# A change to a kernel

A Trainium2 kernel in raw Bass. Each change is traced through the code before it is run; then its result is given, and at the end why.

## The inputs

From the reference program:

~~~python
kernel_name = 'mk_recurrent_d2_jaxref_r8_5a699d'
~~~

The reference program's inputs, by name, type and shape:

~~~text
L0_attn_x: float32 [1, 1024, 256]
L0_attn_wq: float32 [256, 256]
L0_attn_wk: float32 [256, 64]
L0_attn_wv: float32 [256, 64]
L0_attn_wo: float32 [256, 256]
L0_ffn_gate: float32 [256, 32]
L0_ffn_gate_up_proj: float32 [32, 256, 192]
L0_ffn_down_proj: float32 [32, 96, 256]
L1_attn_W_qkv: float32 [256, 8192]
L1_attn_W_z: float32 [256, 4096]
L1_attn_W_b: float32 [256, 32]
L1_attn_W_a: float32 [256, 32]
L1_attn_conv_w: float32 [8192, 4]
L1_attn_dt_bias: float32 [32]
L1_attn_A_log: float32 [32]
L1_attn_norm_w: float32 [128]
L1_attn_W_out: float32 [4096, 256]
L1_ffn_Wr: float32 [256, 8]
L1_ffn_Wg: float32 [8, 256, 176]
L1_ffn_Wu: float32 [8, 256, 176]
L1_ffn_Wd: float32 [8, 176, 256]
~~~

## The kernel

This version passes the check below. Parts that the changes do not touch are left out, as marked.

~~~python
from contextlib import ExitStack
import numpy as np
import concourse.bass as bass
from concourse import mybir
ALU = mybir.AluOpType
ACT = mybir.ActivationFunctionType
AX = mybir.AxisListType
F32 = mybir.dt.float32
BF16 = mybir.dt.bfloat16
I32 = mybir.dt.int32
U32 = mybir.dt.uint32
P = 128
T, D = 1024, 256
NC = T // P
KT = D // P
# ... lines 16 to 27 left out
LEVELS = 7
# ... lines 29 to 37 left out
class Chain:
    def __init__(self, eng, sem, base=0):
        self.eng, self.sem, self.base, self.n = eng, sem, base, 0
# ... lines 41 to 43 left out
    def wait(self):
        self.eng.wait_ge(self.sem, self.base + self.n)
# ... lines 46 to 65 left out
def pool_expert_rows(nc, step, sel, width, experts):
    for part in range(3):
        ap = sel[ESEL * part:ESEL * part + ESEL, :]
        step.link(nc.gpsimd.affine_select(out=ap, in_=ap, compare_op=ALU.is_ge, fill=0.0, base=0,
                                          pattern=[[1, experts * width]], channel_multiplier=-width))
        step.link(nc.gpsimd.affine_select(out=ap, in_=ap, compare_op=ALU.is_ge, fill=0.0, base=width - 1,
                                          pattern=[[-1, experts * width]], channel_multiplier=width))
def dve_route(dve, step, logits, n_exp, k, rev, w, b, s_logit, s_exp, w3b, w3f):
# ... lines 74 to 76 left out
    def col(ap):
        return ap[:, :].unsqueeze(2).broadcast_to(all_e)
# ... lines 79 to 85 left out
    for n in range(k):
        step.link(dve.tensor_reduce(r1[:, :], left[:, :, 0:n_exp], AX.X, ALU.max))
        step.link(dve.tensor_tensor(pick[:, :, 0:n_exp], left[:, :, 0:n_exp], col(r1), ALU.is_equal))
        step.link(dve.tensor_tensor(pick[:, :, 0:n_exp], pick[:, :, 0:n_exp],
                                    rev[:, 0:n_exp].unsqueeze(1).broadcast_to(all_e), ALU.mult))
# ... lines 91 to 99 left out
    for part in range(3):
        at = slice(ESEL * part, ESEL * part + n_exp)
# ... lines 102 to 105 left out
def build(nc, x, w_attn, w_o, gate0, gu0, down0, w_conv, w_tap, w_z, w_out, w_ba, dt_bias, a_log, norm_w,
          router1, gu1, down1, out):
    with ExitStack() as ctx:
# ... lines 109 to 111 left out
        m.ps = ctx.enter_context(nc.psum_tensor("ps", [P, 8, HALF], F32))
# ... lines 113 to 121 left out
        m.upto = sb("upto", [P, P])
        m.after = sb("after", [P, P])
# ... lines 124 to 164 left out
        m.eg = sb("decays", [P, 3, NV + 2, NC])
# ... lines 166 to 170 left out
def load_stacks(sp, m, group):
    heads = slice(REP * HD * group, REP * HD * (group + 1))
    keys = slice(HD * group, HD * (group + 1))
# ... lines 174 to 184 left out
def stage_inputs(nc, m, x, w_attn, w_o, gate0, down0):
    with ExitStack() as ctx:
        def sb(name, shape, dt=F32):
            return ctx.enter_context(nc.sbuf_tensor(name, shape, dt))
        def sem(name):
            return ctx.enter_context(nc.semaphore(name))
        ps = m.ps
# ... lines 192 to 231 left out
        def split_of(n):
            rows = P if n < 2 else NKC
            banks = slice(4 + 2 * n, 6 + 2 * n) if n < 2 else slice(0, 2)
# ... lines 235 to 259 left out
        def _(pool):
            step = Chain(pool, s_pool)
            g = nc.gpsimd
            def select(ap, op, base, pattern, cm, fill):
                step.link(g.affine_select(out=ap, in_=ap, compare_op=op, fill=fill, base=base,
# ... lines 265 to 278 left out
            step(g.iota(irev[:], pattern=[[-1, E0]], base=E0, channel_multiplier=0))
            step(g.iota(icst[:, E_OF], pattern=[[1, E0]], base=0, channel_multiplier=0))
            step(g.iota(icst[:, E_NEXT], pattern=[[P, E0]], base=P, channel_multiplier=0))
            step(g.iota(icst[:, E_SHIFT], pattern=[[-P, E0]], base=P * (E0 - 1), channel_multiplier=0))
            step(g.iota(icst[:, E_THR], pattern=[[P, E0]], base=P, channel_multiplier=0))
            step(g.iota(icst[:, E_BASE], pattern=[[P, E0]], base=0, channel_multiplier=0))
            step(g.memset(m.upto[:], 1.0))
# ... lines 286 to 295 left out
            select(m.upto[:], ALU.is_ge, 0, [[1, P]], -1, 0.0)
            step(g.tensor_copy(uptob[:], m.upto[:]))
# ... lines 298 to 303 left out
            pool.sem_inc(s_const, 1)
# ... lines 305 to 307 left out
        def _(dve):
# ... lines 309 to 335 left out
            step.link(dve.tensor_tensor(hot[:], ixf[:].unsqueeze(3).broadcast_to(four),
                                        fcst[:, E_OF].unsqueeze(1).unsqueeze(1).broadcast_to(four), ALU.is_equal))
# ... lines 338 to 341 left out
            step(dve.tensor_tensor(m.wsel[:], m.wsel[:], wsum[:].unsqueeze(2).broadcast_to([P, NC, TOP0]), ALU.mult))
# ... lines 343 to 349 left out
            step(dve.tensor_tensor(ge[:], slots, fcst[:, E_NEXT].unsqueeze(1).broadcast_to(all_e), ALU.is_gt))
# ... lines 351 to 354 left out
            step.link(dve.tensor_tensor(ge[:], ge[:], dm[:].unsqueeze(1).broadcast_to(all_e), ALU.mult))
            step.link(dve.tensor_tensor(sl[:], ge[:], slots, ALU.add))
            step.link(dve.tensor_tensor(hot[:], hot[:], sl[:].unsqueeze(2).broadcast_to(four), ALU.mult))
# ... lines 358 to 362 left out
        def _(pe):
# ... lines 364 to 398 left out
            pe.matmul(ps[:, 0, 0:NC * E0], onesb[0:E0, :], base_e[:].unsqueeze(1).broadcast_to([E0, NC, E0]),
# ... lines 400 to 422 left out
def stage_maxima_and_moe0(nc, m, gu0):
# ... lines 424 to 427 left out
    with ExitStack() as ctx:
        def sb(name, shape, dt=F32):
            return ctx.enter_context(nc.sbuf_tensor(name, shape, dt))
        def sem(name):
            return ctx.enter_context(nc.semaphore(name))
        ps = m.ps
# ... lines 434 to 448 left out
        s_t, s_xt, s_gu, s_th = sem("turned"), sem("turned_copied"), sem("gate_up_made"), sem("tanh_made")
# ... lines 450 to 465 left out
        def _(sp):
            def load_rows(g, b):
                sp.dma_start(xg[:, b], m.slots_x[bass.ds(g * HALF, HALF), :].rearrange("(t p) d -> p t d", p=P)).then_inc(s_xg[b], 16)
# ... lines 469 to 473 left out
            def load_weights_of(j, g, b):
                experts = [sp.value_load(m.table[0:1, bass.ds(j * 2 * G0 + b * G0 + t, 1)], min_val=0, max_val=E0 - 1) for t in range(G0)]
                for t, e in enumerate(experts):
                    sp.dma_start(wg[:, b].rearrange("p k w g f -> p (k w) g f")[:, :, t, :],
                                 gu0.rearrange("i p (a g f) -> i g p a f", g=G0, f=F0)[bass.ds(e // G0, 1), bass.ds(e % G0, 1)]
                                 .rearrange("i g p a f -> (i g p) a f")).then_inc(s_wg[b], 16)
                sp.wait_ge(s_d, g * 2 - 2)
                for t, e in enumerate(experts):
                    sp.dma_start(wd[:, b, t, :], m.down_rows[bass.ds(e, 1)].rearrange("g f d -> (g f) d")).then_inc(s_wd[b], 16)
            def store_outputs(g, b):
                sp.dma_start(m.slots_y[bass.ds(g * HALF, HALF), :].rearrange("(t p) d -> p t d", p=P), ys[:, b]).then_inc(m.s_ystored[b], 16)
# ... lines 485 to 521 left out
        def _(pool):
# ... lines 523 to 525 left out
            for c in range(NC):
                for n in range(TOP0):
                    g.indirect_dma_start(m.slots_x, bass.IndirectOffsetOnAxis(ap=m.slot[:, c, n:n + 1], axis=0),
# ... lines 529 to 535 left out
            for n in range(2):
                s = 1 << (FIRST + n)
                ap = m.lmask[:, n, :].rearrange("p (b s) -> p b s", s=s)
                step.link(g.affine_select(out=ap, in_=ap, compare_op=ALU.is_ge, fill=0.0, base=-s,
                                          pattern=[[-2 * s, P // (2 * s)], [0, s]], channel_multiplier=1))
                step.link(g.affine_select(out=ap, in_=ap, compare_op=ALU.is_ge, fill=0.0, base=2 * s - 1,
                                          pattern=[[2 * s, P // (2 * s)], [0, s]], channel_multiplier=-1))
        @block.tensor
        def _(pe):
            done = 0
            def scores(upto):
                nonlocal done
                for n in range(done, upto):
# ... lines 549 to 557 left out
                    if op == 0:
                        for h in range(REP):
                            score(b, h * P, h, 0, 0, P, h == 0)
                        mm = pe.matmul(ps[:, b, :], m.future[:], m.identb[:].unsqueeze(1).broadcast_to([P, REP, P]), start=False, stop=True)
                    elif op == 1:
                        for h in range(REP):
                            score(b + h // 2, (h % 2) * 2 * P, h, 1, 0, 2 * P, h % 2 == 0)
                        for q in range(2):
                            mm = pe.matmul(ps[:, b + q, :].rearrange("p (h n) -> p h n", h=2)[:, :, P:], m.future[:],
                                           m.identb[:].unsqueeze(1).broadcast_to([P, 2, P]), start=False, stop=True)
# ... lines 568 to 580 left out
                done = max(done, upto)
            def turn(g, h):
                if h == 0:
                    pe.wait_ge(s_xg[g % 2], 16 * (g // 2 + 1))
                if turn_count(g, h):
                    pe.wait_ge(s_xt, turn_count(g, h))
# ... lines 587 to 590 left out
            def turn_m(late, h, count):
                nh = NH - REP * EARLY if late else REP * EARLY
                pe.wait_ge(s_m3, 1 + late)
                pe.wait_ge(s_xt, count)
# ... lines 595 to 597 left out
            def gate_up(g, which, half):
                if which == 0 and half == 0:
                    pe.wait_ge(s_wg[g % 2], weights_in(g))
                    pe.wait_ge(s_xt, turn_count(g, 1) + 1)
                    if g:
                        pe.wait_ge(s_gs, g)
                for t in (2 * half, 2 * half + 1):
# ... lines 605 to 607 left out
                if half == 1:
# ... lines 609 to 652 left out
        def _(act):
            def copy_turned(g, h):
# ... lines 655 to 657 left out
                nc.scalar.copy(xgT[:, g % 2, :, 2 * h * P:2 * (h + 1) * P], ps[:, 0, :].rearrange("p (k n) -> p k n", k=KT)).then_inc(s_xt, 1)
            def copy_m(late, h, count):
                act.wait_ge(s_t, count + 1)
                rows = 3 * (NH - REP * EARLY) if late else 3 * REP * EARLY
                nc.scalar.copy(mT[late][:, h * HALF:(h + 1) * HALF], ps[0:rows, 0, :]).then_inc(s_xt, 1)
# ... lines 663 to 669 left out
            for g in range(STEPS):
# ... lines 671 to 682 left out
                if g == M_STEP:
                    for h in range(2):
                        copy_m(0, h, turn_count(g + 1, 1) + 1 + h)
                    act.wait_ge(s_xt, turn_count(g + 1, 1) + 3)
# ... lines 687 to 695 left out
            act.wait_ge(s_xt, 2 * STEPS + 4)
            act.dma_start(m.scratch_m[1], mT[1][:]).then_inc(m.s_mst, 16)
        @block.vector
        def _(dve):
# ... lines 700 to 717 left out
            def split_m(late):
# ... lines 719 to 729 left out
                dve.sem_inc(s_m3, 1)
# ... lines 731 to 757 left out
def stage_attention(nc, m):
    with ExitStack() as ctx:
        def sb(name, shape, dt=F32):
            return ctx.enter_context(nc.sbuf_tensor(name, shape, dt))
        def sem(name):
            return ctx.enter_context(nc.semaphore(name))
        ps = m.ps
# ... lines 765 to 774 left out
        s_ot, s_inv, s_yn, s_yt, s_yT, s_s, s_dve = (sem("o_transposed"), sem("inv_made"), sem("y_normed"), sem("y_transposed"),
# ... lines 776 to 784 left out
        def _(pool):
            for b in range(2):
                pool.wait_ge(m.s_ystored[b], 16 * STEPS // 2)
            for c in range(NC):
                if c > 1:
                    pool.wait_ge(s_mix, c - 1)
                for n in range(TOP0):
                    nc.gpsimd.indirect_dma_start(got[:, c % 2, n, :], None, m.slots_y,
                                                 bass.IndirectOffsetOnAxis(ap=m.slot[:, c, n:n + 1], axis=0)).then_inc(s_got[c % 2], 16)
        @block.tensor
        def _(pe):
            def group(i):
                def pv(kt):
# ... lines 798 to 801 left out
                    for half in range(2):
                        lo = max(kt * P, half * HALF)
                        hi = (half + 1) * HALF
                        if lo >= hi:
                            continue
                        for h in range(REP):
                            mm = pe.matmul(ps[32 * h:32 * h + 32, 6 + half, lo - half * HALF:HALF], vst[:, kt, :],
                                           pr[:, kt % 2, h, lo - kt * P:hi - kt * P], start=kt == 0, stop=kt == 4 * half + 3)
                    mm.then_inc(s_pv, 1)
                for kt in range(NC):
                    cols = T - kt * P
                    for h in range(REP):
# ... lines 814 to 817 left out
                        while done < cols:
                            w = min(HALF, cols - done)
                            mm = pe.matmul(ps[:, b0 + done // HALF, 0:w], m.kst[:, bass.ds(i, 1), kt * P:(kt + 1) * P],
                                           m.qst[:, bass.ds(i * REP + h, 1), kt * P + done:kt * P + done + w],
# ... lines 822 to 829 left out
            pe.sem_inc(s_pv, 2)
# ... lines 831 to 843 left out
            def turn_y(n):
# ... lines 845 to 850 left out
                mm.then_inc(s_yt, 1)
# ... lines 852 to 870 left out
        def _(act):
            act.sem_inc(s_pr, 3)
# ... lines 873 to 885 left out
            for n in range(NC // 2):
                act.wait_ge(s_yt, n + 1)
# ... lines 888 to 890 left out
        def _(dve):
            step = Chain(dve, s_dve)
            dve.sem_inc(s_o, 1)
# ... lines 894 to 906 left out
            def normalise(c):
# ... lines 908 to 910 left out
                dve.tensor_tensor(w_yn[:, c, :].rearrange("p (h d) -> p h d", d=HD), src[:, :, 0:HD],
                                  inv[:, c, :].unsqueeze(2).broadcast_to([P, NH, HD]), ALU.mult).then_inc(s_yn, 1)
            def mix(n):
                pair = slice(2 * n, 2 * n + 2)
# ... lines 915 to 935 left out
DOUBLINGS = [(lv, e) for lv in range(FIRST, LEVELS) for e in range(2)]
ND = len(DOUBLINGS)
NT = ND - 2
LO, HI = slice(0, P // 2), slice(P // 2, P)
# ... lines 940 to 944 left out
def stage_l1(nc, m, router1, w_ba, dt_bias, a_log, norm_w, w_tap, gu1, down1, w_conv, w_z, w_out, out):
    with ExitStack() as ctx:
        def sb(name, shape, dt=F32):
            return ctx.enter_context(nc.sbuf_tensor(name, shape, dt))
        def sem(name):
            return ctx.enter_context(nc.semaphore(name))
        ps = m.ps
# ... lines 952 to 968 left out
        knat = sb("k_nat", [P, NC, P])
        ke = sb("k_nat_decayed", [P, 2, NC, P])
        vnat = sb("v_nat", [P, 2, NC, P])
        gm_q = sb("gmask_Q", [P, 2, NC, P])
        e_p = sb("decay_P", [P, 2, NC, P])
        ua = sb("att_U", [P, 2, NC, 2, P])
# ... lines 975 to 989 left out
        xs = sb("X", [P, 2, NC, P // 2])
        st = sb("S", [P, 2, P])
# ... lines 992 to 1001 left out
        tanh_moe = xs[:].rearrange("p e c n -> p (e c n)")
        xs32 = xs[:, :, 0:NC // 2, :].rearrange("p e c (q n) -> p e (c q) n", q=2)
        gm_room = gm_q[:].rearrange("p e c n -> p (e c n)")
        qd = gm_room[:, 0:NC * P].rearrange("p (e c n) -> p e c n", e=2, c=NC)
# ... lines 1006 to 1011 left out
        ep_room = e_p[:].rearrange("p e c n -> p (e c n)")
        ke_room = ke[:].rearrange("p e c n -> p (e c n)")
        ua_room = ua[:].rearrange("p e c a i -> p (e c a i)")
# ... lines 1015 to 1040 left out
        s_ab, s_eab, s_g, s_gc, s_eg = (sem("ab_shifted"), sem("ab_exped"), sem("g_made"), sem("g_summed"),
                                        sem("decays_made"))
        s_tp = sem("taps_halved")
        s_wgu, s_wd = [[sem(f"moe_{name}_in_{b}") for b in range(2)] for name in ("gate_up", "down")]
        s_gp, s_up, s_row = sem("gate_made"), sem("up_made"), sem("weight_row_made")
        s_th, s_gs, s_hu, s_h = sem("tanh_made"), sem("gate_silu_made"), sem("hidden_unscaled"), sem("hidden_made")
        s_dn, s_yc = sem("down_made"), sem("moe_outputs_copied")
        s_wc, s_wz, s_wo, s_egr = sem("w_conv_in"), sem("w_z_in"), sem("w_out_in"), sem("decay_rows_in")
        s_xin = sem("x_in")
        s_pj, s_raw, s_conv, s_tc, s_cvd = (sem("projected"), sem("raw_copied"), sem("convolved"), sem("conv_tanh"),
                                            sem("conv_done"))
        s_taps, s_dconv, s_rn, s_irk, s_a1 = (sem("taps_staged"), sem("tap_added"), sem("rsqrts_made"), sem("norms_made"),
                                              sem("a1_made"))
        s_kqt, s_kn, s_acc = sem("kq_transposed"), sem("k_nat_made"), sem("squares_summed")
        s_kqe, s_ke, s_hm, s_etot = (sem("kq_decayed_made"), sem("k_nat_decayed_made"),
                                            sem("a1_spreads_made"), sem("etot_staged"))
        s_gm, s_d, s_e, s_kk, s_u = sem("gmask_made"), sem("D_made"), sem("E_made"), sem("kk_made"), sem("U_made")
        s_u32, s_um, s_uc, s_rk, s_ch = sem("U32_copied"), sem("U32_masked"), sem("U16_made"), sem("rows_spread"), sem("chain")
        s_p0, s_p1 = sem("P_spread_0"), sem("P_spread_1")
# ... lines 1060 to 1065 stand in the diff
        s_zp, s_tz, s_zs, s_oz, s_var, s_rr, s_og = (sem("z_made"), sem("z_tanh"), sem("z_silu"), sem("oz_made"),
                                                     sem("o_var_made"), sem("o_rsqrt_made"), sem("og_made"))
        s_tm, s_gated, s_mixed, s_out = sem("moe_tanh"), sem("moe_gated"), sem("outputs_mixed"), sem("out_stored")
        s_dve, s_init, s_passed = sem("dve_steps"), sem("constants_made"), sem("waits_passed")
        block = ctx.enter_context(nc.Block())
        def sc(name, e, c):
            return scal[:, NAMES[name], e, c:c + 1]
        def place(lv, c, h):
            j, hi = c // 2, int(h is HI)
            if lv == FIRST:
                return h, c, 0, c, 0, c
            return (LO, HI)[c % 2], 2 * j + hi, hi, j, c % 2, j
        def halves(e):
            turned = ps[:, 2 + e, :].rearrange("p (j h n) -> p j h n", h=2, n=64)
            return [(h, odd, turned[(LO, HI)[odd], :, int(h is HI), :]) for h in (HI, LO) for odd in range(2)]
        def base(lv, e):
            return (e, (4, 0)[e], (4, 1)[e])[lv - FIRST]
        def chunks(ap):
            return ap.rearrange("p c i -> p (c i)")
# ... lines 1085 to 1095 left out
        def _(sp):
            def decay_rows(pair):
                sp.dma_start(egr[:].rearrange("p e t -> p (e t)"), pair.rearrange("h t -> (h t)").unsqueeze(0).broadcast_to([P, 2 * T])
# ... lines 1099 to 1119 left out
            with sp.Fori(0, NK) as i:
                sp.wait_ge(s_kqe, i * 7 + 7)
                decay_rows(m.egc_rows[bass.ds(2 * i + 2, 2), :])
                sp.wait_ge(s_pj, i * 8 + 8)
                sp.dma_start(wc[:].rearrange("p k n -> p (k n)"), w_conv[bass.ds(i + 1, 1)].rearrange("i p n -> (i p) n")).then_inc(s_wc, 16)
                sp.wait_ge(s_zp, i * NC + 1)
                sp.dma_start(wz[:].rearrange("p k n -> p (k n)"), w_z[bass.ds(i, 1)].rearrange("i p n -> (i p) n")).then_inc(s_wz, 16)
                sp.wait_ge(s_op, i * 4 + 4)
                sp.dma_start(wo[:].rearrange("p e n -> p (e n)"), w_out[bass.ds(i, 1)].rearrange("i p n -> (i p) n")).then_inc(s_wo, 16)
# ... lines 1129 to 1136 left out
        def _(pe):
            pe.sem_inc(s_zp, 1)
            def project(r, n):
                if n == 0:
                    pe.wait_ge(s_wc, r * 16 + 16)
                if n > 1:
                    pe.wait_ge(s_raw, r * 8 + n - 1)
# ... lines 1144 to 1147 left out
            def turn_kq(r, j, base=6):
                if j == 0:
                    pe.wait_ge(s_cvd, r * 4 + 2)
                    pe.wait_ge(s_raw, r * 8 + 8)
                if j >= 2:
                    pe.wait_ge(s_acc, r * 16 + 4 * (j - 1))
                for q in range(4):
                    c = 4 * (j % 2) + q
                    mm = pe.transpose(ps[:, base + j % 2, q * P:(q + 1) * P], cv[:, 1 - j // 2, c * P:(c + 1) * P], m.ident[:])
# ... lines 1157 to 1161 left out
            def turn_outputs(i, n):
                half, e = n // 2, n % 2
                if e == 0:
                    pe.wait_ge(s_og, i * 2 + half + 1)
                for c in range(4):
                    mm = pe.transpose(ps[:, n, c * P:(c + 1) * P], o[:, 4 * half + c, e, :], m.ident[:])
# ... lines 1168 to 1178 left out
            def project_z(i, c, ks=range(KT)):
                if c == 0:
                    pe.wait_ge(s_wz, i * 16 + 16)
                if 0 in ks:
                    pe.wait_ge(s_zs, i * NC + c + 1)
                for k in ks:
                    mm = pe.matmul(ps[:, 5, 0:256], m.xnT[:, k, c * P:(c + 1) * P], wz[:, k, :], start=k == 0, stop=k == KT - 1)
                if KT - 1 in ks:
                    mm.then_inc(s_zp, 1)
            def ring(u, k):
                return ps[:, 4 + (3 * u + k) % 4, :]
            def moe_gate_up(u):
                half, b = u // TILES1, u % 2
                cols = slice(half * HALF, (half + 1) * HALF)
# ... lines 1193 to 1195 left out
                elif u == 1:
                    pe.wait_ge(s_raw, 8)
# ... lines 1198 to 1212 left out
                else:
                    pe.wait_ge(s_raw, 8)
# ... lines 1215 to 1241 left out
            for u in range(MOE_UNITS):
# ... lines 1243 to 1245 left out
                if u == 3:
# ... lines 1247 to 1249 left out
                    pe.matmul(ps[:, 2, 0:NV * NC], m.upto[:], gall, start=True, stop=True)
                    pe.matmul(ps[:, 2, NV * NC:], m.after[:], gall, start=True, stop=True)
                    pe.matmul(ps[:, 3, 0:NV * NC], m.ones[:], gall, start=True, stop=True).then_inc(s_gc, 1)
                if u == 5:
                    pe.wait_ge(s_eg, 3)
                    for n in range(2):
                        mm = pe.transpose(ps[:, 3, NV * NC + n * P:NV * NC + (n + 1) * P],
                                          m.eg[:, 0, 16 * n:16 * n + 16, :].rearrange("p h c -> p (h c)"), m.ident[:])
# ... lines 1258 to 1266 left out
            with pe.Fori(0, NK) as i:
                pe.wait_ge(s_gm, i + 1)
                for b in range(4):
# ... lines 1270 to 1273 left out
                    pe.matmul(ps[:, b, :], m.after[:], chunks(gm_q[:, b // 2, 4 * (b % 2):4 * (b % 2) + 4, :]),
                              start=True, stop=False)
                    mm = pe.matmul(ps[:, b, :], m.identb[:], m.future[:].unsqueeze(1).broadcast_to([P, 4, P]),
# ... lines 1277 to 1324 left out
                for lv in range(FIRST, LEVELS - 1):
                    s = 1 << lv
                    n0 = 2 * (lv - FIRST)
                    for e in range(2):
                        if lv > FIRST:
                            pe.wait_ge(s_yt, i * NT + n0 + e - 1)
                        pe.sem_inc(s_passed, 1)
                        for c in range(NC):
                            for h in (LO, HI):
                                g, at, bank, slot, _, _ = place(lv, c, h)
                                dst = ps[g, bank + base(lv, e), slot * 32:(slot + 1) * 32].rearrange("p (b s) -> p b s", s=s)
                                mm = pe.matmul(dst, ua[h, e, c, 1, h], qd[h, e, c, :].rearrange("p (b t s) -> p b t s", t=2, s=s)[:, :, 0, :],
                                               start=True, stop=True)
                        mm.then_inc(s_x, 1)
                    for e in range(2):
                        pe.wait_ge(s_xt, i * ND + n0 + e + 1)
                        if lv > FIRST:
                            pe.wait_ge(s_pt, i * ND + n0 + e - 1)
                        pe.sem_inc(s_passed, 1)
                        for c in range(NC):
                            for h in (LO, HI):
                                g, at, _, _, bank, slot = place(lv, c, h)
                                mm = pe.matmul(ps[h, bank + base(lv, e), slot * 32:(slot + 1) * 32], pd[g, e, at, :], xs32[g, e, at, :], start=True, stop=True)
                        mm.then_inc(s_y, 1)
                    if lv == FIRST:
                        project(i + 1, 7)
                    for e in range(2):
                        pe.wait_ge(s_yt, i * NT + n0 + e + 1)
# ... lines 1353 to 1372 stand in the diff
                pe.wait_ge(s_kqe, i * 7 + 7)
                for c in range(NC):
                    bank = 3 + c % 2
                    if c:
                        for e in range(2):
                            pe.wait_ge(s_S, i * 14 + 2 * c + e - 1)
                            mm = pe.matmul(ps[:, 1, e * P:(e + 1) * P], kqe[:, e, 1, c * P:(c + 1) * P], st[:, e, :], start=True, stop=True)
                        mm.then_inc(s_ks, 1)
                        if c > 1:
                            pe.wait_ge(s_o, i * NC + c)
                        for e in range(2):
                            pe.matmul(ps[:, bank, e * P:(e + 1) * P], kqe[:, e, 0, c * P:(c + 1) * P], st[:, e, :], start=e == 0, stop=False)
                    if c in (3, 5):
                        turn_kq(i + 1, 2 + c // 4)
                    elif 0 < c < NC - 1:
                        project_z(i, c + 1, (0,))
                    if c:
                        pe.wait_ge(s_r, i * 7 + c)
                    for e in range(2):
                        mm = pe.matmul(ps[:, 1, e * P:(e + 1) * P], e_p[:, e, c, :], vnat[:, e, c, :], start=True, stop=True)
                    mm.then_inc(s_w, 1)
                    if c in (0, 3, 5):
                        project_z(i, c + 1)
                    elif c < NC - 1:
                        project_z(i, c + 1, (1,))
                    if c == 0:
                        pe.wait_ge(s_ke, i * 2 + 2)
                    pe.wait_ge(s_wa, i * NC + c + 1)
                    if c < NC - 1:
                        for e in range(2):
                            pe.matmul(ps[:, SU_BANK[e], 0:P], ke[:, e, c, :], wsb[:, e, :], start=True, stop=True).then_inc(s_su, 1)
                    for e in range(2):
                        mm = pe.matmul(ps[:, bank, e * P:(e + 1) * P], ua[:, e, c, 0, :], wsb[:, e, :], start=c == 0, stop=c == 0 or e == 1)
                    mm.then_inc(s_aw, 1)
            pe.wait_ge(s_o, NK * NC + 1)
            for half in range(2):
                for n in (2 * half, 2 * half + 1):
                    turn_outputs(NK, n)
                for n in (2 * half, 2 * half + 1):
                    project_out(NK, n)
        @block.scalar
        def _(act):
            def copy_raw(r, n):
# ... lines 1416 to 1422 left out
                nc.scalar.copy(raw[:, n // 2, at:at + HALF], ps[:, 6 + n % 2, :]).then_inc(s_raw, 1)
# ... lines 1424 to 1428 left out
            def copy_knat(r, h, base=6):
                act.wait_ge(s_kqt, r * 4 + h + 1)
                if not isinstance(r, int) and h == 0:
                    act.wait_ge(s_ke, r * 2)
                nc.scalar.copy(knat[:, 4 * h:4 * h + 4, :], ps[:, base + h, :].rearrange("p (c n) -> p c n", n=P)).then_inc(s_kn, 1)
            def sum_square(r, n, c, base=6):
# ... lines 1435 to 1438 left out
                nc.scalar.activation(osq[:], ps[:, base + c // 4, (c % 4) * P:(c % 4 + 1) * P], ACT.Square,
# ... lines 1440 to 1446 left out
            def turn_out(i, n):
                act.wait_ge(s_ot, i * 4 + n + 1)
                half, e = n // 2, n % 2
                nc.scalar.activation(oT[:, e, half * HALF:(half + 1) * HALF], ps[:, n, :], ACT.Copy,
# ... lines 1451 to 1455 left out
            def copy_moe(half):
                act.wait_ge(s_dn, TILES1 * (half + 1))
                nc.scalar.copy(m.yacc[:, 4 * half:4 * half + 4, :].rearrange("p c d -> p (c d)"), two_banks(2 * half)).then_inc(s_yc, 1)
                act.wait_ge(s_yc, half + 1)
                if half:
                    act.wait_ge(s_gated, 1)
                nc.scalar.activation(tanh_moe, m.yacc[:, 4 * half:4 * half + 4, :].rearrange("p c d -> p (c d)"), ACT.Tanh, scale=0.5
# ... lines 1463 to 1477 left out
            for u in range(MOE_UNITS):
# ... lines 1479 to 1482 left out
                if u == 4:
                    act.wait_ge(s_gc, 1)
                    for n, src in enumerate((ps[:, 2, 0:NV * NC], ps[:, 2, NV * NC:], ps[:, 3, 0:NV * NC])):
                        nc.scalar.activation(m.eg[:, n, 0:NV, :].rearrange("p h c -> p (h c)"), src, ACT.Exp).then_inc(s_eg, 1)
# ... lines 1487 to 1504 left out
            with act.Fori(0, NK) as i:
                for b in range(4):
                    act.wait_ge(s_d, i * 4 + b + 1)
                    nc.scalar.activation(chunks(e_p[:, b // 2, 4 * (b % 2):4 * (b % 2) + 4, :]), ps[:, b, :], ACT.Exp).then_inc(s_e, 1)
# ... lines 1509 to 1511 left out
                nc.scalar.copy(pc[:], eye1[:].unsqueeze(1).broadcast_to([P, UNITS, BLK])).then_inc(s_ch, 1)
                act.wait_ge(s_u, i * 4 + 4)
                uu = ua[:, :, :, 1, :].rearrange("p e c i -> p (e c) i")
                for q in range(4):
                    rows = slice(32 * q, 32 * q + 32)
# ... lines 1517 to 1522 left out
                for e in range(2):
                    act.wait_ge(s_vt, i * 2 + e + 1)
                    for c in range(NC):
                        nc.scalar.activation(vnat[:, e, c, :], ps[:, (6, 4)[e] + c // 4, (c % 4) * P:(c % 4 + 1) * P], ACT.Copy,
                                             scale=irk[:, c:c + 1]).then_inc(s_vn, 1)
                for n in range(5):
                    copy_raw(i + 1, n)
                for e in range(2):
                    act.wait_ge(s_qt, i * 2 + e + 1)
                    for h, odd, src in halves(e):
                        last = nc.scalar.copy(qd[h, e, odd::2, :], src)
                    last.then_inc(s_q, 1)
                    copy_raw(i + 1, 5 + e)
                tanh_conv(i + 1, 0)
                for n, (lv, e) in enumerate(DOUBLINGS[:NT]):
                    if n == 0:
                        copy_raw(i + 1, 7)
                    act.wait_ge(s_t, i * NT + n + 1)
                    if lv == FIRST:
                        nc.scalar.copy(chunks(pd[:, e]), ps[:, 2 + e, :]).then_inc(s_pt, 1)
                    else:
                        for h, odd, src in halves(e):
                            last = nc.scalar.copy(e_p[h, e, odd::2, h], src)
                        last.then_inc(s_pt, 1)
                tanh_conv(i + 1, 1)
# ... lines 1548 to 1554 stand in the diff
                    nc.scalar.copy(wsb[:].rearrange("p e n -> p (e n)"), ps[:, 1, 0:2 * P]).then_inc(s_wa, 1)
                    if c < NC - 1:
                        tanh_z(i, c + 1)
                    if c == 0:
                        for h in range(2):
                            copy_knat(i + 1, h)
                    if c == 3:
                        tanh_conv(i + 1, 2)
                    sum_square(i + 1, c // 4, 2 * (c % 4))
                    sum_square(i + 1, c // 4, 2 * (c % 4) + 1)
                    if c:
                        variance(i, c - 1)
                variance(i, NC - 1)
            for n in range(4):
                turn_out(NK, n)
        @block.gpsimd
        def _(pool):
            g = nc.gpsimd
            def passed():
# ... lines 1574 to 1581 stand in the diff
                passed()
                g.tensor_scalar(sse[:], ss[:, 0, :], 1e-6, None, ALU.add).then_inc(s_rn, 1)
                pool.wait_ge(s_rn, r * 3 + 1)
                g.tensor_tensor(rn[:], sse[:], m.minus_half[:, 0:1].broadcast_to([P, NC]), ALU.pow).then_inc(s_rn, 1)
                pool.wait_ge(s_rn, r * 3 + 2)
                g.tensor_tensor(rk2[:], rn[:], rn[:], ALU.mult).then_inc(s_rn, 1)
                pool.wait_ge(s_rn, r * 3 + 3)
                g.tensor_tensor(irk[:], sse[:], rn[:], ALU.mult).then_inc(s_irk, 1)
                g.tensor_tensor(scal[:, NAMES["a1"]], m.beta[:, heads, :], rk2[:].unsqueeze(1).broadcast_to([P, 2, NC]),
                                ALU.mult).then_inc(s_a1, 1)
            def rsqrt_outputs(i, half):
                of = slice(4 * half, 4 * half + 4)
                n = i * 6 + 3 * half
                g.tensor_scalar(ro[:, of], var[:, of], 1.0 / DK, None, ALU.mult).then_inc(s_rr, 1)
                pool.wait_ge(s_rr, n + 7)
                g.tensor_tensor(ro[:, of], ro[:, of], epsq[:, of].unsqueeze(2).broadcast_to([P, 4, 2]), ALU.add).then_inc(s_rr, 1)
                pool.wait_ge(s_rr, n + 8)
                g.tensor_tensor(ro[:, of], ro[:, of], m.minus_half[:, 0:1].unsqueeze(2).broadcast_to([P, 4, 2]), ALU.pow).then_inc(s_rr, 1)
            def decayed(c):
                at = slice(c * P, (c + 1) * P)
                for e in range(2):
                    op = g.tensor_tensor(kqe[:, e, :, at], cv[:, 0:2, at], egr[:, e, at].unsqueeze(1).broadcast_to([P, 2, P]), ALU.mult)
                op.then_inc(s_kqe, 1)
            def totals(r):
                heads = slice(0, 2) if isinstance(r, int) else bass.ds(2 * r, 2)
                g.tensor_copy(scal[:, NAMES["etot"]], m.eg[:, 2, heads, :]).then_inc(s_etot, 1)
            def fix(ap, op, base, pattern, cm, fill):
                fix.n += 1
                g.affine_select(out=ap, in_=ap, compare_op=op, fill=fill, base=base, pattern=pattern,
# ... lines 1611 to 1619 left out
            pool.sem_inc(s_sel, 1)
# ... lines 1621 to 1634 left out
            for b in range(NB - 1):
                ap = row[:, :, b * BLK:(b + 1) * BLK]
                g.affine_select(out=ap, in_=ap, compare_op=ALU.not_equal, fill=1.0, base=-BLK * b,
# ... lines 1638 to 1645 left out
            totals(0)
            pool.wait_ge(s_cvd, 2)
            pool.wait_ge(s_egr, 16)
            passed()
            for c in range(1, NC):
                decayed(c)
            pool.wait_ge(s_dve, 7)
            passed()
            with pool.Fori(0, NK) as i:
                pool.wait_ge(s_acc, i * 16 + 16)
                passed()
                g.tensor_scalar(epsq[:], ss[:, 1, :], 1e-6 * DK, 1e-12 * DK, ALU.mult, ALU.add).then_inc(s_hm, 1)
                pool.wait_ge(s_a1, i + 1)
                a1 = scal[:, NAMES["a1"]].rearrange("p e c -> p (e c)")
                g.tensor_tensor(hm[:], a1.unsqueeze(2).broadcast_to([P, UNITS, 2]),
                                hmask[:].unsqueeze(1).broadcast_to([P, UNITS, 2]), ALU.mult).then_inc(s_hm, 1)
                g.tensor_tensor(a1d[:], a1.unsqueeze(2).broadcast_to([P, UNITS, BLK]),
                                eye1[:].unsqueeze(1).broadcast_to([P, UNITS, BLK]), ALU.mult).then_inc(s_hm, 1)
                pool.wait_ge(s_o, i * NC + 1)
# ... lines 1665 to 1672 stand in the diff
                pool.wait_ge(s_ch, i * SUBS + SUBS)
                pool.wait_ge(s_u, i * 4 + 4)
                g.tensor_tensor(pd[:, 1].rearrange("p c (b i) -> p c b i", i=BLK),
                                pc[:, NC:, :].unsqueeze(2).broadcast_to([P, NC, NB // 2, BLK]),
                                bmask4[:].unsqueeze(1).unsqueeze(3).broadcast_to([P, NC, NB // 2, BLK]), ALU.mult).then_inc(s_p1, 1)
                pool.wait_ge(s_x, i * ND + ND)
                pool.wait_ge(s_cvd, i * 4 + 6)
                gmask(i + 1)
                pool.wait_ge(s_ot, i * 4 + 4)
                def gate_z(c):
                    pool.wait_ge(s_var, i * 16 + 2 * c + 2)
                    pool.wait_ge(s_zs, i * NC + c + 2)
                    oc = o[:, c].rearrange("p e n -> p (e n)")
                    g.tensor_tensor(oc, oc, zs[:, c, :], ALU.mult).then_inc(s_oz, 1)
                pool.wait_ge(s_egr, i * 16 + 32)
                for c in range(1, NC):
                    if c < NC - 1:
                        pool.wait_ge(s_su, i * 14 + 2 * c + 1)
                    else:
# ... lines 1692 to 1698 stand in the diff
                    gate_z(c - 1)
                    if c == 4:
                        rsqrt_outputs(i, 0)
                gate_z(NC - 1)
                rsqrt_outputs(i, 1)
                totals(i + 1)
        @block.vector
        def _(dve):
            step = Chain(dve, s_dve)
            def conv_op(r, t, k):
                if k == 0:
                    dve.wait_ge(s_raw, r * 8 + 2 * t + 2)
                    dve.wait_ge(s_taps, r + 1)
                at = TAPS - 1 - k
                if k == 0:
                    op = dve.tensor_scalar(cv[:, t, :], raw[:, t, at:at + T], tap[:, t, TAPS - 1:TAPS], None, ALU.mult)
                elif k < TAPS:
                    op = dve.scalar_tensor_tensor(out=cv[:, t, :], in0=raw[:, t, at:at + T], scalar=tap[:, t, at:at + 1],
                                                  in1=cv[:, t, :], op0=ALU.mult, op1=ALU.add)
# ... lines 1718 to 1735 left out
            def gate_outputs(i, half):
                of = slice(4 * half, 4 * half + 4)
                dve.wait_ge(s_rr, i * 6 + 3 * half + 3)
                dve.wait_ge(s_oz, i * NC + 4 * half + 4)
                dve.tensor_tensor(o[:, of], o[:, of], ro[:, of].unsqueeze(3).broadcast_to([P, 4, 2, P]), ALU.mult).then_inc(s_og, 1)
            def gates_shift():
                l1.link(dve.tensor_copy(beta.rearrange("p h (b c) -> p h b c", b=2),
                                        ba_in[:, :, :, E1:E1 + NV].rearrange("p b c h -> p h b c")))
                l1.link(dve.tensor_tensor(za.rearrange("p h (b c) -> p h b c", b=2),
                                          ba_in[:, :, :, E1 + NV:].rearrange("p b c h -> p h b c"),
                                          dtb.unsqueeze(2).unsqueeze(3).broadcast_to([P, NV, 2, NC // 2]), ALU.add))
                l1.link(dve.scalar_tensor_tensor(out=sa, in0=za, scalar=-1.0, in1=za, op0=ALU.mult, op1=ALU.min))
                dve.sem_inc(s_ab, 1)
# ... lines 1749 to 1764 left out
            def gates_end():
                l1.link(dve.scalar_tensor_tensor(out=pol, in0=pol, scalar=2.0, in1=sa, op0=ALU.mult, op1=ALU.mult))
                l1.link(dve.scalar_tensor_tensor(out=pol, in0=za, scalar=0.0, in1=pol, op0=ALU.max, op1=ALU.add))
                l1.link(dve.tensor_tensor(pol, pol, alg.unsqueeze(2).broadcast_to([P, NV, NC]), ALU.mult))
                l1.link(dve.tensor_scalar(m.g[:, 0:NV, :], pol, -1.0, -110.0, ALU.mult, ALU.max))
                dve.tensor_copy(m.g[:, NV:, :], m.g[:, 0:2, :]).then_inc(s_g, 1)
            def gate_moe(half):
                dve.wait_ge(s_tm, half + 1)
                acc = m.yacc[:, 4 * half:4 * half + 4, :].rearrange("p c d -> p (c d)")
# ... lines 1774 to 1799 left out
            dve.sem_inc(s_w3, 1)
# ... lines 1801 to 1803 left out
            for u in range(MOE_UNITS):
# ... lines 1805 to 1819 left out
                if u == 14:
                    dve.wait_ge(s_eg, 3)
                    l1.link(dve.tensor_copy(m.eg[:, :, NV:, :], m.eg[:, :, 0:2, :]))
# ... lines 1823 to 1837 left out
            dve.sem_inc(s_ya, 1)
            dve.sem_inc(s_rr, 6)
            dve.sem_inc(s_og, 1)
            dve.sem_inc(s_oz, NC)
            dve.wait_ge(s_dn, MOE_UNITS)
            dve.wait_ge(s_egst, 48)
            dve.sem_inc(s_o, 1)
            dve.sem_inc(s_zs, 1)
            gate_moe(1)
            with dve.Fori(0, NK) as i:
# ... lines 1848 to 1850 left out
                for b in range(4):
                    dve.wait_ge(s_kk, i * 4 + b + 1)
                    kk = ps[:, 4 + b, :].rearrange("p (c a n) -> p c a n", c=2, a=2)
                    for e in range(2):
                        op = dve.tensor_tensor(ua[:, e, 2 * b:2 * b + 2, :, :], kk,
                                               e_p[:, e, 2 * b:2 * b + 2, :].unsqueeze(2).broadcast_to([P, 2, 2, P]), ALU.mult)
# ... lines 1857 to 1862 left out
                dve.tensor_tensor(u32[:], ps[:, U_BANK, :].rearrange("p (u t i) -> p u t i", t=2, i=BLK),
                                  hm[:].unsqueeze(3).broadcast_to([P, UNITS, 2, BLK]), ALU.mult).then_inc(s_um, 1)
# ... lines 1865 to 1887 left out
                dve.tensor_tensor(pd[:, 0].rearrange("p c (b i) -> p c b i", i=BLK),
                                  pc[:, 0:NC, :].unsqueeze(2).broadcast_to([P, NC, NB // 2, BLK]),
                                  bmask4[:].unsqueeze(1).unsqueeze(3).broadcast_to([P, NC, NB // 2, BLK]), ALU.mult).then_inc(s_p0, 1)
# ... lines 1891 to 1898 left out
                for lv in range(FIRST, LEVELS - 1):
                    s, n0 = 1 << lv, 2 * (lv - FIRST)
                    for e in range(2):
                        dve.wait_ge(s_x, i * ND + n0 + e + 1)
                        mask = lmask[:, lv - FIRST, :].unsqueeze(1).broadcast_to([P, NC, 32])
                        if lv == FIRST:
                            made, taken = ps[:, e, 0:NC * 32].rearrange("p (c n) -> p c n", c=NC), xs32[:, e]
                        else:
                            made = ps[:, base(lv, e):base(lv, e) + 2, 0:NC * 16].rearrange("p b (j n) -> p b j n", n=32)
                            taken = xs32[:, e].rearrange("p (j b) n -> p b j n", b=2)
                            mask = lmask[:, lv - FIRST, :].unsqueeze(1).unsqueeze(1).broadcast_to([P, 2, NC // 2, 32])
                        dve.tensor_tensor(taken, made, mask, ALU.mult).then_inc(s_xt, 1)
                    for e in range(2):
                        dve.wait_ge(s_y, i * ND + n0 + e + 1)
                        if lv == FIRST:
                            dst = qd[:, e].rearrange("p c (b t s) -> p c b t s", t=2, s=s)[:, :, :, 0, :]
                            made = ps[:, e, 0:NC * 32].rearrange("p (c b s) -> p c b s", c=NC, s=s)
                        else:
                            dst = qd[:, e, :, 0:s].rearrange("p (j b) n -> p b j n", b=2)
                            made = ps[:, base(lv, e):base(lv, e) + 2, 0:NC * 16].rearrange("p b (j n) -> p b j n", n=s)
# ... lines 1919 to 1926 stand in the diff
                    dve.wait_ge(s_aw, i * NC + c + 1)
                    dve.tensor_copy(o[:, c].rearrange("p e n -> p (e n)"), ps[:, 3 + c % 2, 0:2 * P]).then_inc(s_o, 1)
                for c in range(NC):
                    if c:
                        dve.wait_ge(s_ks, i * 7 + c)
                        dve.tensor_tensor(vnat[:, :, c, :], vnat[:, :, c, :], ps[:, 1, 0:2 * P].rearrange("p (e n) -> p e n", e=2),
                                          ALU.subtract).then_inc(s_r, 1)
                    if c == 6:
                        gate_outputs(i + 1, 0)
                    elif c < NC - 1:
                        more(1)
                    if c < NC - 1:
                        if c == 0:
                            dve.wait_ge(s_etot, i + 1)
                        for e in range(2):
                            dve.wait_ge(s_su, i * 14 + 2 * c + e + 1)
                            if c == 0:
                                op = dve.tensor_copy(st[:, e, :], ps[:, SU_BANK[e], 0:P])
                            else:
# ... lines 1946 to 1955 left out
            def mix_out(n):
                pair = slice(2 * n, 2 * n + 2)
# ... lines 1958 to 1962 left out
            early, late = slice(0, NC // 2), slice(NC // 2, NC)
# ... lines 1964 to 2012 left out
~~~

## The check

Each version is built for the chip and then run in the instruction-level simulator with its race detector on. The run must end, and the outputs must be finite and agree with the reference within bounds. A version can fail by a data race, a semaphore race, a deadlock, NaN or inf, wrong values, a read of memory that it has not written, or a refusal by the build. The simulator fills memory that was never written with NaN and refuses most reads of bytes that still belong to an earlier tile.

## Change 1, to the kernel above

~~~diff
--- before.py
+++ after.py
@@ -1060,6 +1060,7 @@
         s_vt, s_vn, s_qt, s_q = sem("v_transposed"), sem("v_nat_made"), sem("P_transposed"), sem("Q_begun")
         s_x, s_xt, s_y, s_yt, s_t, s_pt = (sem("X_made"), sem("X_taken"), sem("QX_made"), sem("QX_taken"), sem("Q_transposed"),
                                            sem("P_made"))
+        s_xa, s_xta = sem("X_first_half_made"), sem("X_first_half_taken")
         s_ot, s_ote, s_op, s_ya = sem("o_transposed"), sem("oT_made"), sem("out_made"), sem("y_added")
         s_ks, s_r, s_w, s_wa = sem("KS_made"), sem("R_made"), sem("W_made"), sem("W_copied")
         s_su, s_S, s_aw, s_o = sem("S_update"), sem("S_made"), sem("O_made"), sem("O_copied")
@@ -1353,20 +1354,47 @@
                         for j in range(NC // 2):
                             mm = pe.transpose(ps[:, 2 + e, j * P:(j + 1) * P], qd[:, e, 2 * j:2 * j + 2, :].rearrange("p c n -> p (c n)"), m.ident[:])
                         mm.then_inc(s_t, 1)
-                for e in range(2):
-                    pe.wait_ge(s_yt, i * NT + NT + e - 1)
-                    pe.sem_inc(s_passed, 1)
-                    for c in range(NC):
-                        mm = pe.matmul(ps[HI, base(LEVELS - 1, e), c * 64:(c + 1) * 64], ua[LO, e, c, 1, HI], qd[LO, e, c, :], start=True, stop=True)
-                    mm.then_inc(s_x, 1)
-                project_z(i, 0)
-                for e in range(2):
-                    pe.wait_ge(s_xt, i * ND + NT + e + 1)
-                    pe.wait_ge(s_pt, i * ND + NT + e - 1)
-                    pe.sem_inc(s_passed, 1)
-                    for c in range(NC):
-                        mm = pe.matmul(ps[LO, base(LEVELS - 1, e), c * 64:(c + 1) * 64], xs[HI, e, c, :], e_p[HI, e, c, HI], start=True, stop=True)
-                    mm.then_inc(s_y, 1)
+                def x_corner(e, c):
+                    return pe.matmul(ps[HI, (6, 0)[e] + c // 4, c % 4 * 64:(c % 4 + 1) * 64], ua[LO, e, c, 1, HI], qd[LO, e, c, :], start=True, stop=True)
+                def p_corner(e, c):
+                    return pe.matmul(ps[LO, (6, 0)[e] + c // 4, c % 4 * 64:(c % 4 + 1) * 64], xs[HI, e, c, :], e_p[HI, e, c, HI], start=True, stop=True)
+                pe.wait_ge(s_yt, i * NT + NT - 1)
+                pe.wait_ge(s_raw, i * 8 + 16)
+                pe.sem_inc(s_passed, 1)
+                for half, made in ((0, s_xa), (1, s_x)):
+                    for c in range(4 * half, 4 * half + 4):
+                        mm = x_corner(0, c)
+                    mm.then_inc(made, 1)
+                project_z(i, 0, (0,))
+                pe.wait_ge(s_yt, i * NT + NT)
+                pe.wait_ge(s_pt, i * ND + NT - 1)
+                pe.wait_ge(s_xta, i * 2 + 1)
+                pe.sem_inc(s_passed, 1)
+                for c in range(4):
+                    mm = x_corner(1, c)
+                    if c == 3:
+                        mm.then_inc(s_xa, 1)
+                    p_corner(0, c)
+                pe.wait_ge(s_xt, i * ND + NT + 1)
+                pe.sem_inc(s_passed, 1)
+                for c in range(4, NC):
+                    mm = x_corner(1, c)
+                    if c == NC - 1:
+                        mm.then_inc(s_x, 1)
+                    mm = p_corner(0, c)
+                mm.then_inc(s_y, 1)
+                project_z(i, 0, (1,))
+                pe.wait_ge(s_pt, i * ND + NT)
+                pe.wait_ge(s_xta, i * 2 + 2)
+                pe.sem_inc(s_passed, 1)
+                for c in range(4):
+                    p_corner(1, c)
+                pe.wait_ge(s_xt, i * ND + NT + 2)
+                pe.sem_inc(s_passed, 1)
+                for c in range(4, NC):
+                    mm = p_corner(1, c)
+                mm.then_inc(s_y, 1)
+                pe.wait_ge(s_pt, i * ND + NT + 1)
                 for j in range(2):
                     turn_kq(i + 1, j)
                 pe.wait_ge(s_pt, i * ND + ND)
@@ -1548,7 +1576,8 @@
                 tanh_z(i, 0)
                 for e in range(2):
                     act.wait_ge(s_y, i * ND + NT + e + 1)
-                    nc.scalar.activation(e_p[LO, e, :, HI], ps[LO, base(LEVELS - 1, e), :].rearrange("p (c n) -> p c n", c=NC), ACT.Copy,
+                    nc.scalar.activation(e_p[LO, e, :, HI].rearrange("p (b c) n -> p b c n", b=2),
+                                         ps[LO, (6, 0)[e]:(6, 0)[e] + 2, 0:256].rearrange("p b (c n) -> p b c n", c=4), ACT.Copy,
                                          scale=-1.0).then_inc(s_pt, 1)
                 for c in range(NC):
                     act.wait_ge(s_w, i * NC + c + 1)
@@ -1574,8 +1603,11 @@
                 pool.sem_inc(s_passed, 1)
             def gmask(r):
                 gsrc = m.g[:, 0:2, :] if isinstance(r, int) else m.g[:, bass.ds(2 * r, 2), :]
-                g.tensor_tensor(gm_q[:], m.upto[:].unsqueeze(1).unsqueeze(1).broadcast_to([P, 2, NC, P]),
-                                gsrc.unsqueeze(3).broadcast_to([P, 2, NC, P]), ALU.mult).then_inc(s_gm, 1)
+                for e in range(2):
+                    for c in range(0, NC, 2):
+                        op = g.tensor_tensor(gm_q[:, e, c:c + 2], m.upto[:].unsqueeze(1).broadcast_to([P, 2, P]),
+                                             gsrc[:, e, c:c + 2].unsqueeze(2).broadcast_to([P, 2, P]), ALU.mult)
+                op.then_inc(s_gm, 1)
             def scalars(r):
                 heads = slice(0, 2) if isinstance(r, int) else bass.ds(2 * r, 2)
                 pool.wait_ge(s_acc, r * 16 + NC)
@@ -1665,8 +1697,11 @@
                 pool.wait_ge(s_kn, i * 2 + 2)
                 passed()
                 for e in range(2):
-                    g.tensor_tensor(ke[:, e], knat[:], m.eg[:, 1, bass.ds(2 * i + e, 1), :].rearrange("p h c -> p (h c)").unsqueeze(2)
-                                    .broadcast_to([P, NC, P]), ALU.mult).then_inc(s_ke, 1)
+                    for half in range(2):
+                        of = slice(4 * half, 4 * half + 4)
+                        op = g.tensor_tensor(ke[:, e, of], knat[:, of], m.eg[:, 1, bass.ds(2 * i + e, 1), of].rearrange("p h c -> p (h c)")
+                                             .unsqueeze(2).broadcast_to([P, NC // 2, P]), ALU.mult)
+                    op.then_inc(s_ke, 1)
                 pool.wait_ge(s_conv, i * 4 + 4)
                 passed()
                 g.tensor_copy(tap[:], m.taps[:, bass.ds(i + 1, 1), :, :].rearrange("p a b c -> p (a b) c")).then_inc(s_taps, 1)
@@ -1692,7 +1727,7 @@
                         pool.wait_ge(s_aw, i * NC + NC)
                     passed()
                     decayed(c)
-                    if c == 6:
+                    if c == 5:
                         pool.wait_ge(s_vn, i * 2 + 2)
                         pool.wait_ge(s_hm, i * 3 + 3)
                         scalars(i + 1)
@@ -1919,8 +1954,10 @@
                         dve.tensor_tensor(dst, dst, made, ALU.subtract).then_inc(s_yt, 1)
                     more(2 + lv - FIRST)
                 for e in range(2):
+                    dve.wait_ge(s_xa, i * 2 + e + 1)
+                    dve.tensor_copy(xs[HI, e, 0:4], ps[HI, (6, 0)[e], 0:256].rearrange("p (c n) -> p c n", c=4)).then_inc(s_xta, 1)
                     dve.wait_ge(s_x, i * ND + NT + e + 1)
-                    dve.tensor_copy(xs[HI, e], ps[HI, base(LEVELS - 1, e), :].rearrange("p (c n) -> p c n", c=NC)).then_inc(s_xt, 1)
+                    dve.tensor_copy(xs[HI, e, 4:NC], ps[HI, (7, 1)[e], 0:256].rearrange("p (c n) -> p c n", c=4)).then_inc(s_xt, 1)
                 more(1)
                 silu_z(i, 0)
                 def outputs(c):
~~~

### Trace

1. Inventory of the hunks.
 - Semaphores: `s_xa` and `s_xta` are added.
 - PE: the last level moves from PSUM banks 4 (e=0) and 1 (e=1) to banks 6,7 and 0,1. It is split into half-bank groups, with `project_z(i, 0)` split in two and a wait on `s_pt` before `turn_kq`.
 - ACT: the `e_p[LO, e, :, HI]` copy reads two banks, 256 columns each.
 - Pool: `gmask` becomes several small multiplies with one increment. The `ke` product becomes two halves per e.
 - Pool: `scalars(i + 1)` moves from c == 6 to c == 5.
 - DVE: the X copy becomes two copies per e.

2. Constants. `base` takes three entries for FIRST to LEVELS-1, so FIRST = 4, ND = 6 and NT = 4. `place` puts the level-5 e=0 products in banks 4,5 and the e=1 products in 0,1. Transposes use banks 2,3, projections 6,7 and z bank 5.

3. Are banks 6,7 free when `x_corner(0, c)` writes them? `project(i+1, 7)` writes bank 7 and ACT's `copy_raw` reads it. `s_raw` stands at 8 after round 0 and gains 8 per trip, so all of round i+1 gives i*8+16. That is exactly the added `pe.wait_ge(s_raw, i * 8 + 16)`. Trip 0 waits for 16 and trip 3 for 40. The v transposes for e=0 in 6,7 are read by ACT before its raw copies, so the same wait covers them. PE issued project 7 in the FIRST level, before this wait, so no cycle arises.

4. Does `x_corner(0)` have its qd? It reads `qd[LO, 0]`, last written by the level-5 e=0 subtract, whose `s_yt` value is i*4+3. The wait `i * NT + NT - 1` equals that. `x_corner(1)` needs i*4+4, and the wait is `i * NT + NT`. The latter also shows that DVE has read the level-5 products in banks 0,1 before they are overwritten.

5. Half by half for trip 0. `x_corner(0, 0..3)` fills bank 6 HI, s_xa=1. c=4..7 fills bank 7 HI, s_x=5. DVE waits s_xa≥1, reads bank 6, s_xta=1; it waits s_x≥5, reads bank 7, s_xt=5. PE waits s_xta≥1, then interleaves `x_corner(1, c)` in bank 0 HI with `p_corner(0, c)` in bank 6 LO. It waits s_xt≥5, then uses bank 1 HI and bank 7 LO. DVE takes s_xa≥2 for bank 0 and s_x≥6 for bank 1. PE waits s_xta≥2 before bank 0 LO and s_xt≥6 before bank 1 LO. Trip 1 begins at s_xa=2, s_xta=2, s_x=6, s_xt=6, matching `i * 2 + e + 1` and `i * ND + NT + e + 1`.

6. PSUM conflicts. DVE reads bank 6 while PE writes bank 7, and each LO write into a bank follows the DVE read of its HI part. The Trainium skill's PSUM page makes two engines in one bank and quadrant an error, and two row tiles writing one bank at once need separation too. `x_corner` has K on LO and `p_corner` has K on HI, so they are different row tiles. The interleaved pairs use banks 0/6 and 1/7, never one shared bank. Reuse of one bank by the other row tile is separated by a DVE round trip.

7. Are the operands of `p_corner` ready? It reads `xs[HI, e, c, :]` and `e_p[HI, e, c, HI]`. The latter is written by ACT's level-5 copies, s_pt i*6+3 and i*6+4. The waits are `i * ND + NT - 1` and `i * ND + NT`. The early half relies on s_xta, the late half on s_xt. `xs[HI, e, 0:4]` occupies the bytes of `xs32[HI, e]`, read by the level-5 product. DVE has already waited for both level-5 `s_y` values, so the overwrite is ordered.

8. ACT read and bank reuse. `s_y` for e=0 comes after `p_corner(0, 7)`. ACT reads `ps[LO, 6:8, 0:256]` as [64,2,4,64] into the matching view of e_p. 4*64 columns per bank are all written. Meanwhile PE is in banks 5 and 0,1. `turn_kq(i + 1, 0)` rewrites bank 6; the added `s_pt` ≥ i*ND+NT+1 is the ACT read of e=0, and the HI parts were read before s_xt+1. For e=1, banks 0,1 are released by the retained `pe.wait_ge(s_pt, i * ND + ND)` before the chunk loop writes bank 1.

9. Can the new waits close a cycle? ACT before its e=0 copy does `tanh_z(i, 0)`, which needs `s_zp`. PE raises it in `project_z(i, 0, (1,))`, ahead of the `s_pt` ≥ NT+1 wait. DVE runs its four copies without needing anything from after them. `tanh_conv(i+1, 1)` depends on DVE convolution work; its lines are left out, but ACT had to pass it before the e=0 copy in the old order too, and the printed DVE order places `more(...)` before the X copies. No turned k or q is needed by that path on the printed lines.

10. Split z accumulation. k=0 starts in bank 5 and k=1 adds later. The matmuls between carry start=True, which clears written bits only in their own banks 0,1,6,7. Bank 5 also held level-5 e=0 data, last read at s_yt i*4+3, already waited for. The sum is intact, and `s_zp` still rises once.

11. gmask. `gm_q[:, e, c:c + 2]`, both inputs and the output are [P, 2, P]; c = 0,2,4,6 and e = 0,1 make eight operations covering everything. qd aliases gm_q, but its last reader is `x_corner(1, 7)`, which raises the final `s_x` that Pool waits for; `p_corner` reads no qd. Is one increment on the last enough? Each Q7 core takes its queue in order over its own 16 partitions, and an instruction completes only once all eight cores have, so the last completion covers the earlier ones.

12. ke. `m.eg[:, 1, bass.ds(...), of].rearrange("p h c -> p (h c)")` merges a size-1 h of stride 8 with c of size 4. Would a strict stride test refuse it? The `gu0` load merges "(i g p)" with a size-1 g whose stride is F0, unrelated to p's span, and it builds. So size-1 dims are passed over. `op.then_inc(s_ke, 1)` stands once per e, two per trip, matching `i * 2 + 2`, and knat's overwrite waits for that count.

13. scalars at c == 5. It reads `ss[:, 0, :]`, made by ACT at chunks 0..3, and waits `s_acc` ≥ (i+1)*16+8. Pool first waits s_su i*14+11, raised after PE's c=5 `turn_kq(i + 1, 3)`, which itself waits for that `s_acc` value. So no new stall. Overwritten `irk` was read by ACT's vnat copies, before those squares in ACT order. Overwritten a1 in `scal` was read by hm and a1d, covered by `s_hm` ≥ i*3+3. Any reader in the left-out lines cannot be judged. The DVE need for `s_rr` at its c == 6 comes from Pool's c == 4, unaffected.

14. Weighing. Every count traced above lands on its producer for first and later trips, and no ring of waits appears. The riskiest access is PE's write of banks 6,7 and their reuse by `turn_kq`, closed by `pe.wait_ge(s_raw, i * 8 + 16)` and `pe.wait_ge(s_pt, i * ND + NT + 1)`. The remaining doubt lies in left-out lines around the moved `scalars`. The forecast is a pass.

Verdict before the run: it passes the check (chance of passing: 88 in 100).

### Result

The version passed the check. It also gave the right result on a Trainium2 chip.

## Why change 1 passed

A near version failed with a data race:

~~~text
PsumBankConflict: PSUM bank conflict (core 0): DVE READ(ps) and the earlier PE WRITE(ps) both use PSUM bank 4, partitions 64-95, and nothing orders them: the earlier instruction is PE instruction #2795 and engine DVE is only synchronized with PE instructions through #2791.
Prior Instruction I-5687 :  PE Matmult out=[dt.float32@ps_set+264640:[[4096, 64], [1, 64]]] in=[dt.float32@gmask_Q_set+448:[[2048, 64], [1, 64]], dt.float32@att_U_set+1984:[[4096, 64], [1, 64]]] start_tensor_calc=True stop_tensor_calc=True tile_size=(64, 64) tile_position=(0, 64)  update:S[X_made]++1
[cut]
~~~

From that version to this one (the hunks that bear on the fault; 2 others are left out):

~~~diff
--- before.py
+++ after.py
@@ -1356,8 +1356,9 @@
                         mm.then_inc(s_t, 1)
                 def x_corner(e, c):
-                    return pe.matmul(ps[HI, base(LEVELS - 1, e), c * 64:(c + 1) * 64], ua[LO, e, c, 1, HI], qd[LO, e, c, :], start=True, stop=True)
+                    return pe.matmul(ps[HI, (6, 0)[e] + c // 4, c % 4 * 64:(c % 4 + 1) * 64], ua[LO, e, c, 1, HI], qd[LO, e, c, :], start=True, stop=True)
                 def p_corner(e, c):
-                    return pe.matmul(ps[LO, base(LEVELS - 1, e), c * 64:(c + 1) * 64], xs[HI, e, c, :], e_p[HI, e, c, HI], start=True, stop=True)
+                    return pe.matmul(ps[LO, (6, 0)[e] + c // 4, c % 4 * 64:(c % 4 + 1) * 64], xs[HI, e, c, :], e_p[HI, e, c, HI], start=True, stop=True)
                 pe.wait_ge(s_yt, i * NT + NT - 1)
+                pe.wait_ge(s_raw, i * 8 + 16)
                 pe.sem_inc(s_passed, 1)
                 for half, made in ((0, s_xa), (1, s_x)):
@@ -1952,9 +1955,8 @@
                     more(2 + lv - FIRST)
                 for e in range(2):
-                    corner = ps[HI, base(LEVELS - 1, e), :].rearrange("p (c n) -> p c n", c=NC)
                     dve.wait_ge(s_xa, i * 2 + e + 1)
-                    dve.tensor_copy(xs[HI, e, 0:4], corner[:, 0:4]).then_inc(s_xta, 1)
+                    dve.tensor_copy(xs[HI, e, 0:4], ps[HI, (6, 0)[e], 0:256].rearrange("p (c n) -> p c n", c=4)).then_inc(s_xta, 1)
                     dve.wait_ge(s_x, i * ND + NT + e + 1)
-                    dve.tensor_copy(xs[HI, e, 4:NC], corner[:, 4:NC]).then_inc(s_xt, 1)
+                    dve.tensor_copy(xs[HI, e, 4:NC], ps[HI, (7, 1)[e], 0:256].rearrange("p (c n) -> p c n", c=4)).then_inc(s_xt, 1)
                 more(1)
                 silu_z(i, 0)
~~~

The fragile place is the early half-copy. DVE starts reading chunks 0 to 3 after `s_xa`, while PE is still writing chunks 4 to 7 of the same `e`. In the near version both halves lay in one bank, `base(LEVELS - 1, e)`, which is bank 4 for `e` = 0. The message names that pair: PE write #2795 updates `X_made` and its input `gmask_Q_set+448` is 7 × 64, so it is `x_corner(0, 7)`. DVE was ordered only through #2791, four matmuls earlier, which is chunk 3. The reader is likely the copy of `corner[:, 0:4]`. The columns are disjoint, but the bank and partitions 64-95 are shared.

The deciding rule is on the Trainium skill's PSUM page, and the message agrees: two engines in one bank and quadrant need an order, whatever the addresses.

Here `(6, 0)[e] + c // 4` puts chunks 0 to 3 in bank 6 or 0 and chunks 4 to 7 in bank 7 or 1, and the DVE copies follow the same split. PE's LO writes return to a bank only after `s_xta` or `s_xt`. Banks 6 and 7 also carry projections, and `pe.wait_ge(s_raw, i * 8 + 16)` covers ACT's reads of them. The block before the change filled a whole bank, and DVE waited for its last matmul through `s_x`.

The trace in hindsight. The forecast was right. Step 6 decided it: "DVE reads bank 6 while PE writes bank 7", with every LO write placed after the DVE read of that bank. This is the hazard the near run exposed. Step 14 ranked the reuse of banks 6 and 7 as riskier; the passing run exercised that reuse, and no run shown removes its waits. Recounted: `s_raw` 16 in trip 0, `s_yt` i*4+3 and i*4+4, `s_pt` i*6+3 to i*6+5, eight `gmask` operations, and `s_su` i*14+11 at c == 5. Step 9 on `tanh_conv` and step 13 on readers of `scal` rested partly on left-out lines, and step 12 inferred the size-1 merge from a DRAM view. The pass settles the build and wait-cycle doubts for this version.

To carry over. When a PSUM result is handed over in halves so that one engine reads the first while TensorE writes the second, check that the halves lie in different banks or quadrants; disjoint columns of one bank are not enough.
